# A change to a kernel

A Trainium2 kernel in raw Bass. Each change is traced through the code before it is run; then its result is given, and at the end why.

## The inputs

From the reference program:

~~~python
kernel_name = 'mk_metaformer_d2_conv_nchw256_r2_0f2673'
~~~

The reference program's inputs, by name, type and shape:

~~~text
x: float32 [2, 128, 48, 48]
L0_conv_qkv_w: float32 [384]
L0_conv_qkv_b: float32 [384]
L0_conv_out_w: float32 [128, 128]
L0_conv_pos_table: float32 [225, 8]
L0_ffn_router_w: float32 [8, 128]
L0_ffn_w1: float32 [8, 128, 128]
L0_ffn_b1: float32 [8, 128]
L0_ffn_w2: float32 [8, 128, 128]
L0_ffn_b2: float32 [8, 128]
L1_conv_W1: float32 [1, 1, 9, 1, 1]
L1_conv_W2: float32 [32, 1, 9, 9]
L1_conv_conv1_w: float32 [32, 128]
L1_conv_conv1_b: float32 [32]
L1_conv_conv2_w: float32 [128, 32]
L1_conv_conv2_b: float32 [128]
L1_conv_gn1_g: float32 [32]
L1_conv_gn1_b: float32 [32]
L1_conv_gnm_g: float32 [32]
L1_conv_gnm_b: float32 [32]
L1_conv_gn2_g: float32 [128]
L1_conv_gn2_b: float32 [128]
L1_ffn_gate_w: float32 [128, 16]
L1_ffn_gate_b: float32 [16]
L1_ffn_w1: float32 [16, 128, 256]
L1_ffn_w2: float32 [16, 128, 256]
L1_ffn_w3: float32 [16, 256, 128]
~~~

## The kernel

This version passes the check below. Parts that the changes do not touch are left out, as marked.

~~~python
import concourse.bass as bass
from concourse import mybir
from contextlib import ExitStack
def metaformer_program(nc, x_tok, params, consts, pos_bias, out_wT, conv1_wT, conv2_wT, w2_rows, w1_conv,
                       router_wT, gate_wT, gate_b, moe0_w1, moe0_w2, moe0_b1, moe0_b2, moe1_w12, moe1_w3, out):
    fp32 = mybir.dt.float32
    i32 = mybir.dt.int32
    ALU = mybir.AluOpType
    ACT = mybir.ActivationFunctionType
    AX = mybir.AxisListType.X
    ds = bass.ds
    P = 128
    NB = 2
    IMG = 48
    NT = IMG * IMG
    TT = NT // P
    HEADS, HD, WS, WK = 8, 16, 4, 8
    NW = IMG // WS
    HW_ = NW // 2
    STEPS = 2 * NW
    Q = WS * WS
    KEYS = WK * WK
    GRID = NW + 1
    GROW = GRID * Q
    TG = 3
    NG = TT // TG
    EX = (8, 16)
    RING = 4
# ... lines 29 to 32 left out
    EMAX = max(EX)
    DG = TG * P
    DN = NB * NG * EX[0]
    DLAG, DRING = 4, 5
# ... lines 37 to 39 left out
    HALF = NT // 4 // 2
    KX, KA = 9, 3
    names = {}
    ctx = ExitStack()
    with ctx:
        def sb(name, shape, dt=fp32):
            return ctx.enter_context(nc.sbuf_tensor(name, shape, dt))
        def S(name):
            if name not in names:
                names[name] = ctx.enter_context(nc.semaphore(name))
            return names[name]
        banks = [ctx.enter_context(nc.psum_tensor(f"bank{i}", [P, 512], fp32)) for i in range(8)]
# ... lines 52 to 55 left out
        XT = [sb(f"residual{b}", [P, TT, P]) for b in range(NB)]
        TN = [sb(f"normed{b}", [P, TT, P]) for b in range(NB)]
        QY = [sb(f"qy{b}", [P, NT]) for b in range(NB)]
        big = sb("padded_or_w12", [P, EX[1] * 512 + 4 * RING * P])
        KG = [big[:, b * GRID * GROW:(b + 1) * GRID * GROW].rearrange("p (y n) -> p y n", n=GROW) for b in range(NB)]
# ... lines 61 to 72 left out
        CM = [sb(f"chan_major{b}", [P, NT]) for b in range(NB)]
        o = 2 * HALF
        HC = [sb("conv_mid", [P, 2, HALF]), moe0[:, 0:o].rearrange("p (h n) -> p h n", n=HALF)]
        HP = [sb("conv_padded", [P, CB, CX]), moe0[:, o:o + CB * CX].rearrange("p (a x) -> p a x", x=CX)]
# ... lines 77 to 86 left out
        CON = sb("consts", [P, 5 * P + HEADS // 2 + 2 + 32 + 7 * 32 + EMAX + J + TT + RING])
        IDN, TRI, ONE, G2, G8 = (CON[:, k * P:(k + 1) * P] for k in range(5))
# ... lines 89 to 95 left out
        (QW, QB, KW, KB, VW, VB, C1B, N1G, N1B, NMG, NMB, C2B, N2G, N2B) = (PRM[:, k:k + 1] for k in range(14))
        QS = sb("q_scaled", [P, 2])
# ... lines 98 to 101 left out
        C2W = sb("conv2_w", [P, P])
# ... lines 103 to 106 left out
        RW = [sb("router_w", [P, EX[0]]), sb("gate_w", [P, EX[1]])]
# ... lines 108 to 113 left out
        RT = sb("route", [P, 6, EMAX * TT])
        RS = sb("route_small", [P, 8, EMAX])
# ... lines 116 to 119 left out
        COMB = sb("combine", [P, NG, EX[0], TG])
# ... lines 121 to 136 left out
        XG, YG = ([big[:, o + (2 * k + h) * RING * P:o + (2 * k + h + 1) * RING * P].rearrange("p (r c) -> p r c", c=P)
# ... lines 138 to 141 left out
        GVB = [sb(f"gn_values{b}", [P, 12]) for b in range(NB)]
        def of_step(a, wy, hf):
            return a[:, :].rearrange("p (r w h q) -> p r w h q", w=HW_, h=2, q=Q)[:, wy, :, hf, :]
        def attend(step, n):
            def at(k):
                b, s = divmod(n - k, STEPS)
# ... lines 148 to 182 stand in the diff
            for k, a in enumerate(srcs):
                ins = nc.tensor.transpose(banks[n % 2][:, k * P:(k + 1) * P], a, IDN)
            ins.then_inc(S("t_full"), 1)
        C1 = ((6, 7), (2, 3))
        TAP = ((6, 7), (4, 5))
        UP = ((6, 7), (4, 5, 3, 2))
        HBANK, YBANK, LBANK, XBANK = (2, 3), (4, 5), (7, 2), 6
# ... lines 190 to 197 stand in the diff
            if r == 0 and (not isinstance(j, int) or b or j // RING >= 2):
# ... lines 199 to 206 stand in the diff
                    phases[name](*where)
        def tile_groups(eng, b, step, lag, experts=True):
            E = EX[1]
            words = EPK[b]
            held = eng.alloc_register(name=f"word_before_{eng.engine.name}{b}") if experts else None
# ... lines 212 to 238 left out
        def _(sp):
            for b in range(NB):
                sp.dma_start(XT[b][:, :, :], x_tok[b]).then_inc(S(f"x_in{b}"), 16)
# ... lines 242 to 246 left out
            for dst, src in ((C1W, conv1_wT), (C2W, conv2_wT), (W1C, w1_conv), (RW[0], router_wT), (RW[1], gate_wT), (GB, gate_b)):
                sp.dma_start(dst[:, :], src).then_inc(S("small_in"), 16)
            sp.dma_start(W2R[:, :, :], w2_rows).then_inc(S("small_in"), 16)
# ... lines 250 to 256 left out
            def windows_out(b):
# ... lines 258 to 260 left out
                for k, half, x0, p0, p1 in ((0, 0, 0, 0, P), (1, 0, 8, 0, P // 2), (1, 1, 0, P // 2, P), (2, 1, 4, 0, P)):
                    dst = two[half][:, x0:x0 + (p1 - p0) // Q].rearrange("g x n c -> (x n) g c")
# ... lines 263 to 273 left out
            def values(n):
# ... lines 275 to 282 left out
                for yb in range(2):
                    src = grid(b)[row + yb][hf:hf + NW].rearrange("(n w x) q c -> w (x q) n c", w=2, x=2)
# ... lines 285 to 303 left out
            def moe(b):
# ... lines 305 to 360 left out
        def _(pool):
# ... lines 362 to 371 left out
            for j in range(1, 7):
                nc.gpsimd.tensor_scalar(BND[:, :], DJ[:, 32 * j:32 * j + 32], W1C[:, j + 1:j + 2], None, ALU.mult).then_inc(S("band"), 1)
                pool.wait_ge(S("band"), 2 * j)
                nc.gpsimd.tensor_tensor(BAND[:, :], BAND[:, :], BND[:, :], ALU.add).then_inc(S("band"), 1)
                pool.wait_ge(S("band"), 2 * j + 1)
            for r in range(4):
                blk = TOEP[32 * r:32 * r + 32, KX + KX // 2, 32 * r:32 * r + 32]
                nc.gpsimd.tensor_tensor(blk, blk, BAND[32 * r:32 * r + 32, :], ALU.add).then_inc(S("toeplitz"), 1)
                pool.wait_ge(S("toeplitz"), r + 1)
            def queries(n, b, row):
                if n % STEPS == 0:
                    pool.wait_ge(S("q_ready"), NG * (b + 1))
# ... lines 384 to 394 left out
            def norm(n):
# ... lines 396 to 402 left out
            def att(hf, at):
# ... lines 404 to 406 left out
                if at(2):
                    norm(at(2)[0])
                if at(0):
# ... lines 410 to 423 stand in the diff
                        pool.wait_ge(S(f"gates{k % 3}"), 16 * (k // 3 + 1))
                    nc.gpsimd.tensor_tensor(HB[n % DRING], HB[n % DRING], GB_[k % 3][:, n % 4, :], ALU.mult).then_inc(S("gated"), 1)
            def pad(b):
                if b == 1:
                    pool.wait_ge(S("y_used"), DN)
                    nc.gpsimd.memset(HP[1][:, :, :], 0.0).then_inc(S("pad_zero"), 1)
            def scatter(b):
                pool.wait_ge(S(f"routed{b}"), 1)
                pool.wait_ge(S(f"sorted_zero{b}"), 16 * (J // RING))
                for t in range(TT):
                    for k in range(2):
                        nc.gpsimd.indirect_dma_start(xs_dram[b], bass.IndirectOffsetOnAxis(ap=POS[b][:, k, t:t + 1], axis=0),
                                                     TN[b][:, t, :], None).then_inc(S(f"scattered{b}"), 16)
            def gather(b):
                for h in range(2):
                    pool.wait_ge(S(f"ys_out{h}"), 16 * (b + 1) * through_buffer(h))
                if b == 0:
                    pool.wait_ge(S("gated"), DN)
                for t in range(TT):
                    if b and t % TG == 0:
                        pool.wait_ge(S("out_ready"), t // TG + 1)
                    for k in range(2):
# ... lines 446 to 462 stand in the diff
                    pe.wait_ge(S("biased"), n - 1)
                for w in range(HW_):
                    k0 = (2 * w + hf) * Q
                    for m in (slice(0, P // 2), slice(P // 2, P)):
                        ins = nc.tensor.matmul(banks[2 + hf][m, w * KEYS:(w + 1) * KEYS], QBD[n % 4][m, w, :],
                                               KG[b][m, row:row + 2, k0:k0 + 2 * Q], start=True, stop=True)
# ... lines 469 to 489 left out
            def project(n, b, row):
                r = row + b * NW
                pe.wait_ge(S("o_out"), n + 1)
                if r:
                    pe.wait_ge(S("attn_y"), r)
# ... lines 495 to 498 left out
            def att(hf, at):
# ... lines 500 to 504 left out
                    transposes(at(3)[0])
                if at(-1):
# ... lines 507 to 531 stand in the diff
                    pe.wait_ge(S("comb_out"), b)
# ... lines 533 to 546 stand in the diff
                                     start=True, stop=True).then_inc(S("h_full"), 1)
                def ym(n):
                    gg, e = divmod(n, EX[0])
                    b, g = divmod(gg, NG)
                    acc = banks[YBANK[gg % 2]]
                    pe.wait_ge(S("gated"), n + 1)
                    if e == 0:
                        if g == 0:
                            pe.wait_ge(S(f"comb_rows{b}"), 16)
                        if gg >= 2:
                            pe.wait_ge(S("y_read"), gg - 1)
                        nc.tensor.matmul(acc[:, 0:DG], CMT[b][0:ROWS, g, :], B2D[:, :], start=True, stop=False)
                    for t in range(TG):
# ... lines 560 to 570 stand in the diff
                nc.tensor.matmul(banks[6][:, 0:TT * E], TRI, RT[:, 5, 0:TT * E], start=True, stop=True)
                nc.tensor.matmul(banks[7][:, 0:TT * E], ONE, RT[:, 5, 0:TT * E], start=True, stop=True).then_inc(S("prefix"), 1)
            def moe(b):
# ... lines 574 to 580 stand in the diff
                        pe.wait_ge(S(f"xs_in{h}"), (j - RING * h) * (16 // (2 * RING)) + 16 * (1 + b * through_buffer(h)))
                    if not isinstance(j, int) or b or j >= 2:
                        pe.wait_ge(S("xt_out"), j - 1 + b * J)
                    nc.tensor.transpose(banks[r % 2][:, 0:P], XS[h * RING + r], IDN).then_inc(S("x_transposed"), 1)
                def hid(j, r):
                    pe.wait_ge(S("xt_out"), j + 1 + b * J)
                    pe.wait_ge(S("w12_copied"), j + 1 + b * J)
                    if not isinstance(j, int) or b or j >= 2:
                        pe.wait_ge(S("hid1"), j - 1 + b * J)
                    for a in range(4):
                        ins = nc.tensor.matmul(banks[2 + r % 2][:, a * P:(a + 1) * P], W12S[r][:, a, :], XTS[r][:, :], start=True, stop=True)
                    ins.then_inc(S("h_full1"), 1)
                def ym(j, r, e):
                    if isinstance(j, int) and j == 0 and b == 0:
                        pe.wait_ge(S("routed1"), 1)
                    pe.wait_ge(S("hid1"), j + 1 + b * J)
                    if not isinstance(j, int) or b or j >= 2:
                        pe.wait_ge(S("y_ready"), j - 1 + b * J)
                    for a in range(2):
                        ins = nc.tensor.matmul(banks[6 + r % 2][:, 0:P], HID[r][:, a * P:(a + 1) * P], W3[:, ds(e, 1), a, :],
                                               start=(a == 0), stop=(a == 1))
                    ins.then_inc(S("y_full1"), 1)
                def step(j, r, h, expert, load):
# ... lines 604 to 606 left out
                    if ok(2):
                        hid(j - 2, (r + 2) % RING)
                    if r == 0:
                        load()
# ... lines 611 to 627 stand in the diff
                    pe.wait_ge(S("gelu"), DN)
                xin = QY[b][:, :].rearrange("p (n y x) -> p n y x", y=WS, x=WS)
                for hh in range(2):
                    for r in range(4):
# ... lines 632 to 638 stand in the diff
                    if b == 0:
# ... lines 640 to 693 stand in the diff
                if n >= 2:
                    act.wait_ge(S("probs"), n - 1)
# ... lines 696 to 707 left out
            def o_out(n, b, row):
# ... lines 709 to 712 left out
                nc.scalar.activation(OS[row % 2][:, :, hf].rearrange("p a w q -> p w a q"), banks[6 + hf][:, 0:192].rearrange("p (w a q) -> p w a q", a=2, q=Q),
                                     ACT.Identity, bias=VB, scale=VW).then_inc(S("o_out"), 1)
            def y_out(b, row):
                act.wait_ge(S("projected"), row + 1 + b * NW)
                nc.scalar.activation(QY[b][:, :].rearrange("p (r w h q) -> p r w h q", w=HW_, h=2, q=Q)[:, row].rearrange("p w h q -> p h w q"),
                                     banks[1][:, 0:NW * Q].rearrange("p (h w q) -> p h w q", h=2, q=Q), ACT.Copy).then_inc(S("attn_y"), 1)
            def att(hf, at):
# ... lines 720 to 722 left out
                    o_out(*at(5))
                if at(3):
# ... lines 725 to 739 stand in the diff
                    e = n % EX[0]
                    nc.scalar.activation(HB[n % DRING], banks[HBANK[n % 2]][:, 0:DG], ACT.Gelu, bias=B1C[:, e:e + 1]).then_inc(S("gelu"), 1)
            def moe(b):
                def xt(j, r):
# ... lines 744 to 746 left out
                    nc.scalar.activation(XTS[r][:, :], banks[r % 2][:, 0:P], ACT.Copy).then_inc(S("xt_out"), 1)
# ... lines 748 to 752 left out
                def tail(j, r, h):
                    act.wait_ge(S("y_full1"), j + 1 + b * J)
                    ys_free(act, b, j, r, h)
                    nc.scalar.activation(YS[h * RING + r], banks[6 + r % 2][:, 0:P], ACT.Copy).then_inc(S("y_ready"), 1)
                def step(j, r, h, expert, load):
                    ok = lambda k: not isinstance(j, int) or 0 <= j - k < J
                    if ok(0):
                        xt(j, r)
                    if ok(2):
                        nonlin(j - 2, (r + 2) % RING)
# ... lines 763 to 806 stand in the diff
            def link(ins):
                chain[0] += 1
                ins.then_inc(S("dve_chain"), 1)
                dve.wait_ge(S("dve_chain"), chain[0])
            tt, ts = nc.vector.tensor_tensor, nc.vector.tensor_scalar
            def tile_stats(b, g):
                for t in range(g * TG, (g + 1) * TG):
# ... lines 814 to 820 stand in the diff
                link(tt(LNV[:, 2, :], ve, vo, ALU.add))
                ts(LNV[:, 0, :], LNV[:, 0, :], 0.5, None, ALU.mult)
# ... lines 823 to 829 stand in the diff
                for t in range(TT):
# ... lines 831 to 837 stand in the diff
                    ts(QS[:, 0:1], QW, HD ** -0.5, None, ALU.mult)
                    ts(QS[:, 1:2], QB, HD ** -0.5, None, ALU.mult).then_inc(S("q_scaled"), 1)
                    for a in range(2):
                        ins = ts(OWP[:, a, :], OWT[:, :], PAR[:, a:a + 1], None, ALU.mult)
# ... lines 842 to 850 stand in the diff
                    nc.vector.tensor_copy(rows[:, NW], rows[:, NW - 1, WS - 1:WS].broadcast_to([P, WS, GRID, WS])).then_inc(S("edge"), 1)
            def three(ap):
                return ap.rearrange("p (w k) -> p w k", k=KEYS)
            def top(n):
# ... lines 855 to 858 left out
                tt(three(SB_[hf]), three(banks[2 + hf][:, 0:W]), BIAS[:, :].unsqueeze(1).broadcast_to([P, HW_, KEYS]), ALU.add).then_inc(S("biased"), 1)
                dve.wait_ge(S("biased"), n + 1)
                nc.vector.tensor_reduce(MXS[:, hf, :], three(SB_[hf]), AX, ALU.max).then_inc(S("maxed"), 1)
            def sums(n):
                hf = n % 2
                dve.wait_ge(S("exps"), n + 1)
                nc.vector.tensor_reduce(RSM[:, hf, :], three(PE_[hf]), AX, ALU.add).then_inc(S("summed"), 1)
# ... lines 866 to 869 left out
            def att(hf, at):
                if at(0):
# ... lines 872 to 888 stand in the diff
                        lambda v: v.unsqueeze(2).broadcast_to([P, TT, E]), lambda v: v.unsqueeze(1).broadcast_to([P, TT, E]))
            def choose(l, b):
                E, n = EX[l], l * NB + b
                c = TT * E
                row, v, over_e, over_t = route_views(l)
                dve.wait_ge(S("logits"), n + 1)
# ... lines 895 to 899 left out
                tt(row(0), lg, over_e(v[0]), ALU.subtract).then_inc(S("logit_shift"), 1)
                dve.wait_ge(S("logit_exp"), n + 1)
# ... lines 902 to 912 left out
                if l:
                    tt(row(5), row(2), row(3), ALU.add).then_inc(S("chosen"), 1)
# ... lines 915 to 920 left out
                if l == 0:
# ... lines 922 to 924 left out
                    parts = [RT[:, k, 0:c].rearrange("p (g t e) -> p g t e", e=E, t=TG) for k in range(2)]
                    tt(COMB[:, :, :, :].rearrange("p g e t -> p g t e"), parts[0], parts[1], ALU.add).then_inc(S("comb_set"), 1)
            def comb_rows(b):
                dve.wait_ge(S("comb_t"), b + 1)
                if b:
                    dve.wait_ge(S("comb_stored0"), 32)
# ... lines 931 to 944 stand in the diff
                if g:
                    dve.wait_ge(S("y_read"), gg)
                    tile_stats(b, g - 1)
                if g == NG - 1:
                    dve.wait_ge(S("y_read"), gg + 1)
                    tile_stats(b, g)
            def slots(b):
                l, E = 1, EX[1]
# ... lines 953 to 957 left out
                nc.vector.memset(RT[:, 1, 0:c], 1.0).then_inc(S("dve_chain"), 1)
# ... lines 959 to 991 left out
            def moe(b):
# ... lines 993 to 997 left out
                def first(j, r):
# ... lines 999 to 1001 left out
                    tt(HID[r][:, :], SG[r % 2][:, :], banks[2 + r % 2][:, 256:512], ALU.mult).then_inc(S("hid1"), 1)
                def step(j, r, h, expert, load):
# ... lines 1004 to 1014 left out
            def combine(b):
                for g in range(NG):
                    for part in range(g, g + (2 if g == NG - 1 else 1)):
                        tiles = [t for t in range(g * TG, (g + 1) * TG) if gather_part(t) == part]
                        dve.wait_ge(S(f"gathered{part}"), 16 * 2 * len(tiles) * (b + 1))
                        for k in range(2):
                            for t in tiles:
                                ins = nc.vector.scalar_tensor_tensor(XT[b][:, t, :], G[k][:, t, :], GATE[b][:, k, t:t + 1], XT[b][:, t, :], ALU.mult, ALU.add)
                            if k == 0:
# ... lines 1024 to 1030 stand in the diff
                link(nc.vector.bn_aggr(gv[:, 2:4], GST[:, 0:len(chunks), :]))
                ts(gv[:, 0:1], gv[:, 2:3], 1.0, None, ALU.mult)
                link(tt(gv[:, 4:5], gv[:, 2:3], gv[:, 2:3], ALU.mult))
                tt(gv[:, 1:2], gv[:, 4:5], gv[:, 3:4], ALU.add).then_inc(S("gn_in"), 1)
                dve.wait_ge(S("gn_sum"), n + 1)
                nc.vector.tensor_copy(gv[:, 2:4], gn_cols(ph)).then_inc(S("gn_read"), 1)
# ... lines 1037 to 1039 left out
                ts(gv[:, 5:6], gv[:, 5:6], 1e-5, None, ALU.add).then_inc(S("gn_var"), 1)
# ... lines 1041 to 1044 left out
                tt(gv[:, 8:9], beta, gv[:, 10:11], ALU.subtract).then_inc(S("gn_coef"), 1)
            def conv1(b):
                dve.wait_ge(S("hc_ready"), 2 * (b + 1))
                gn(("XC", b), [HC[b][:, hh, :] for hh in range(2)], N1G, N1B)
            def conv_mid(b):
                dve.wait_ge(S("conv2"), b + 1)
                dve.wait_ge(S("hp_ready"), b + 1)
                gn(("XM", b), [banks[TAP[b][hh]][:, 0:HALF] for hh in range(2)], NMG, NMB)
            def conv2(b):
# ... lines 1054 to 1073 stand in the diff
    p = np.arange(P)
    j = np.arange(7)[:, None, None] + 1
    d = ((p[None, :, None] % 32) - np.arange(32)[None, None, :] + 4 == j)
    cols = [np.eye(P), p[:, None] < p[None, :], np.ones((P, P)),
# ... lines 1078 to 1083 left out
def kernel(**inputs):
# ... lines 1085 to 1089 left out
    P = 128
# ... lines 1091 to 1097 left out
    index = ((qi - 4 * ky - ty + 7) * 15 + (qj - 4 * kx - tx + 7)).reshape(16, 64)
# ... lines 1099 to 1129 left out
~~~

## The check

Each version is built for the chip and then run in the instruction-level simulator with its race detector on. The run must end, and the outputs must be finite and agree with the reference within bounds. A version can fail by a data race, a semaphore race, a deadlock, NaN or inf, wrong values, a read of memory that it has not written, or a refusal by the build. The simulator fills memory that was never written with NaN and refuses most reads of bytes that still belong to an earlier tile.

## Change 1, to the kernel above

~~~diff
--- before.py
+++ after.py
@@ -148,35 +148,64 @@
                 return (n - k, b, s // 2) if 0 <= b < NB else None
             step(n % 2, at)
         block = ctx.enter_context(nc.Block())
-        order = ([("LNA", b) for b in range(NB)] + [("A", n) for n in range(NB * STEPS + 8)] +
-                 [("YA", 0), ("LR", 0, 0), ("RT", 0, 0), ("D", 0, 4), ("RC", 0, 0), ("RX", 0), ("YA", 1), ("LR", 0, 1),
-                  ("D", 4, 14), ("RT", 0, 1), ("D", 14, 24), ("RC", 0, 1), ("D", 24, 32), ("RX", 1), ("D", 32, DN + DLAG)] +
-                 [("XL", 0), ("XC", 0), ("XT", 0, 0, 1), ("XL", 1), ("XM", 0), ("XC", 1), ("XU", 0), ("XT", 1, 0, 1 / 6), ("XZ", 0),
-                  ("XT", 1, 1 / 6, 4 / 9), ("LR", 1, 0), ("RT", 1, 0), ("RC", 1, 0), ("XT", 1, 4 / 9, 1), ("XM", 1), ("RS", 0),
-                  ("XU", 1), ("XZ", 1), ("LR", 1, 1), ("RT", 1, 1), ("RC", 1, 1), ("RS", 1)] +
-                 [("M", b) for b in range(NB)] + [("F", b) for b in range(NB)])
-        group_base, n_groups = {}, 0
-        for ph in order:
-            if ph[0] in ("LNA", "YA", "RT", "XL", "XZ"):
-                group_base[ph] = n_groups
-                n_groups += NG
-        lns = [ph for ph in order if ph[0] in ("LNA", "LR", "XL")]
-        gns = [ph for ph in order if ph[0] in ("XC", "XM", "XU")]
-        normed_by = {("LNA", b): ("LNA", b) for b in range(NB)} | {("XL", b): ("XL", b) for b in range(NB)} | {
-            ("RT", l, b): ("LR", l, b) for l in range(2) for b in range(NB)}
+        def groups(kind, *where):
+            return [(kind, *where, g) for g in range(NG)]
+        def spread(first, last, pieces):
+            marks = {}
+            for n, *some in pieces:
+                marks.setdefault(n, []).extend(some)
+            assert all(first <= n < last for n in marks)
+            for n in range(first, last):
+                yield ("D", n)
+                yield from marks.get(n, ())
+        def every(start, step, pieces):
+            return [(start + int(k * step), piece) for k, piece in enumerate(pieces)]
+        def taps(b, first, last):
+            return [("XT", b, m, min(m + 3, last)) for m in range(first, last, 3)]
+        def conv_head(b):
+            return [("XC", b), ("XCE", b), ("GN", "XC", b), ("GS", "XC", b), ("GQ", "XC", b), ("XCH", b)]
+        def routing(l, b):
+            return [("LN", "LR", l, b), ("SQ", "LR", l, b), *groups("RT", l, b)]
+        half = DN // 2
+        order = [("LN", "LNA", 0), ("SQ", "LNA", 0), *groups("LNA", 0), ("LN", "LNA", 1), ("SQ", "LNA", 1), *groups("LNA", 1), ("EDGE",),
+                 *[("A", n) for n in range(NB * STEPS + 8)],
+                 *groups("YA", 0), *routing(0, 0), *groups("AN", "LR", 0, 0)]
+        order += spread(0, 4, [])
+        order += [("RC", 0, 0), ("RE", 0, 0), ("RX", 0), *groups("YA", 1), ("LN", "LR", 0, 1)]
+        order += spread(4, half + DLAG, [
+            (7, ("SQ", "LR", 0, 1)), *every(10, 1, groups("RT", 0, 1)), *every(12, 4, groups("AN", "LR", 0, 1)),
+            (17, ("RC", 0, 1)), (19, ("RE", 0, 1)), (33, ("RX", 1))])
+        order += [("LN", "XL", 0)]
+        order += spread(half + DLAG, DN + DLAG, [
+            (55, ("SQ", "XL", 0)), *every(58, 1, groups("XG", 0)), *every(60, 3, groups("AN", "XL", 0)),
+            (65, ("XC", 0)), (66, ("XCE", 0), ("GN", "XC", 0)), (69, ("GS", "XC", 0)), (71, ("GQ", "XC", 0)), (73, ("XCH", 0)),
+            *every(75, 1, taps(0, 0, 54)), (93, ("GN", "XM", 0)), (95, ("GS", "XM", 0)), (97, ("GQ", "XM", 0)), (98, ("XMH", 0))])
+        order += [("LN", "XL", 1), *[("XU", 0, n) for n in range(8)], ("GN", "XU", 0), ("GS", "XU", 0), ("GQ", "XU", 0), ("SQ", "XL", 1),
+                  *groups("XUH", 0), *groups("XG", 1), ("XC", 1), ("XCE", 1), ("GN", "XC", 1), ("GS", "XC", 1), ("GQ", "XC", 1), ("XCH", 1),
+                  *taps(1, 0, 9), *groups("AN", "XL", 0)[:0], *groups("XZ", 0), *groups("AN", "XL", 1), *taps(1, 9, 24),
+                  *routing(1, 0), *taps(1, 24, 36), ("RC", 1, 0), ("RE", 1, 0), *taps(1, 36, 54), ("RS", 0),
+                  ("GN", "XM", 1), ("GS", "XM", 1), ("GQ", "XM", 1), ("XMH", 1), *[("XU", 1, n) for n in range(8)],
+                  ("GN", "XU", 1), ("GS", "XU", 1), ("GQ", "XU", 1), *groups("XUH", 1), *groups("XZ", 1),
+                  *routing(1, 1), ("RC", 1, 1), ("RE", 1, 1), ("RS", 1),
+                  *[("M", b) for b in range(NB)], *[("F", b) for b in range(NB)]]
+        group_no = {ph: k for k, ph in enumerate(ph for ph in order if ph[0] in ("LNA", "YA", "RT", "XG", "XZ"))}
+        lns = [ph[1:] for ph in order if ph[0] == "LN"]
+        gns = [ph[1:] for ph in order if ph[0] == "GN"]
+        normed_by = {"LNA": ("LNA",), "XG": ("XL",), "RT": ("LR",)}
         def t_wait_full(eng, n):
             eng.wait_ge(S("t_full"), n + 1)
         def t_wait_read(eng, n):
             eng.wait_ge(S(f"t_read{n % 2}"), n // 2 + 1)
-        def t_wait_all_read(eng, ph):
-            last = group_base[ph] + NG - 1
-            t_wait_read(eng, last - 1)
-            t_wait_read(eng, last)
+        def t_wait_all_read(eng, *ph):
+            last = [group_no[(*ph, g)] for g in range(NG)]
+            for parity in range(2):
+                t_wait_read(eng, max(n for n in last if n % 2 == parity))
         def t_read(ins, n):
             ins.then_inc(S(f"t_read{n % 2}"), 1)
-        def normed_group(pe, ph, b, g):
-            pe.wait_ge(S("ln_done"), lns.index(normed_by[ph]) * NG + g + 1)
-            pe_group(pe, group_base[ph] + g, [TN[b][:, g * TG + k, :] for k in range(TG)])
+        def normed_group(pe, *ph):
+            kind, *where, b, g = ph
+            pe.wait_ge(S("ln_done"), lns.index((*normed_by[kind], *where, b)) * NG + g + 1)
+            pe_group(pe, group_no[ph], [TN[b][:, g * TG + k, :] for k in range(TG)])
         def pe_group(pe, n, srcs):
             if n >= 2:
                 t_wait_read(pe, n - 2)
@@ -190,8 +219,6 @@
         def gn_cols(ph):
             name, b = ph
             return banks[{"XC": C1, "XM": TAP, "XU": UP}[name][b][0]][:, DG:DG + 2]
-        def ln_no(ph):
-            return lns.index(ph) + 1
         def through_buffer(h):
             return (J // RING + 1 - h) // 2
         def ys_free(eng, b, j, r, h):
@@ -199,8 +226,6 @@
                 eng.wait_ge(S(f"ys_out{h}"), (j - RING * h) * (16 // (2 * RING)) + 16 * b * through_buffer(h))
         def gather_part(t):
             return t // TG if t < TT - 1 else NG
-        def gn_no(ph):
-            return gns.index(ph)
         def run(**phases):
             for name, *where in order:
                 if name in phases:
@@ -410,14 +435,13 @@
                     shift(at(0)[0])
                 if at(-2):
                     queries(*at(-2))
-            def add_normed(ph, b):
-                pool.wait_ge(S("ln_done"), ln_no(ph) * NG)
-                nc.gpsimd.tensor_tensor(XT[b][:, :, :], XT[b][:, :, :], TN[b][:, :, :], ALU.add).then_inc(S(f"normed_added{b}"), 1)
-            def residual(l, b):
-                if l == 0:
-                    add_normed(("LR", 0, b), b)
-            def dense(first, last):
-                for n in range(first, min(last, DN)):
+            def add_normed(*ph):
+                *ln, g = ph
+                b, tiles = ln[-1], slice(g * TG, (g + 1) * TG)
+                pool.wait_ge(S("ln_done"), lns.index(tuple(ln)) * NG + g + 1)
+                nc.gpsimd.tensor_tensor(XT[b][:, tiles, :], XT[b][:, tiles, :], TN[b][:, tiles, :], ALU.add).then_inc(S(f"normed_added{b}"), 1)
+            def dense(n):
+                if n < DN:
                     k = n // 4
                     pool.wait_ge(S("gelu"), n + 1)
                     if n % 4 == 0:
@@ -446,17 +470,14 @@
                         nc.gpsimd.indirect_dma_start(G[k][:, t, :], None, ys_dram[b],
                                                      bass.IndirectOffsetOnAxis(ap=POS[b][:, k, t:t + 1], axis=0)
                                                      ).then_inc(S(f"gathered{gather_part(t)}"), 16)
-            run(A=lambda n: attend(att, n), LR=residual, D=dense, XL=lambda b: add_normed(("XL", b), b), XC=pad, RS=scatter, F=gather)
+            run(A=lambda n: attend(att, n), AN=add_normed, D=dense, XC=pad, RS=scatter, F=gather)
         @block.tensor
         def _(pe):
-            def lna(b):
-                for g in range(NG):
-                    normed_group(pe, ("LNA", b), b, g)
             def scores(n, b, row):
                 hf = n % 2
                 if n == 0:
                     for k in range(NB):
-                        t_wait_all_read(pe, ("LNA", k))
+                        t_wait_all_read(pe, "LNA", k)
                 pe.wait_ge(S("edge"), b + 1)
                 pe.wait_ge(S("qbd"), n + 1)
                 if n >= 2:
@@ -507,25 +528,27 @@
                     scores(*at(-1))
                 if at(4):
                     weigh(at(4)[0])
-            def attended(b):
-                for g in range(NG):
-                    if g == 0:
-                        pe.wait_ge(S("attn_y"), NB * NW)
-                    pe_group(pe, group_base[("YA", b)] + g, [QY[b][:, (g * TG + k) * P:(g * TG + k + 1) * P] for k in range(TG)])
-            def route_a(l, b):
-                E, base = EX[l], group_base[("RT", l, b)]
-                if l == 0 and b == 0:
-                    pe.wait_ge(S("small_in"), 16 * 7)
-                elif l == 0:
-                    pe.wait_ge(S("logit_shift"), 1)
-                for g in range(NG + 1):
-                    if g < NG:
-                        normed_group(pe, ("RT", l, b), b, g)
-                    if g:
-                        t_wait_read(pe, base + g - 1)
-                        for t in range((g - 1) * TG, g * TG):
-                            ins = nc.tensor.matmul(banks[LBANK[l]][:, t * E:(t + 1) * E], CM[b][:, t * P:(t + 1) * P], RW[l][:, :], start=True, stop=True)
-                ins.then_inc(S("logits"), 1)
+            def attended(b, g):
+                if g == 0:
+                    pe.wait_ge(S("attn_y"), NB * NW)
+                pe_group(pe, group_no[("YA", b, g)], [QY[b][:, (g * TG + k) * P:(g * TG + k + 1) * P] for k in range(TG)])
+            def route_a(l, b, g):
+                E = EX[l]
+                if g == 0:
+                    if l == 0 and b == 0:
+                        pe.wait_ge(S("small_in"), 16 * 7)
+                    elif l == 0:
+                        pe.wait_ge(S("logit_shift"), 1)
+                def logits(g):
+                    t_wait_read(pe, group_no[("RT", l, b, g)])
+                    for t in range(g * TG, (g + 1) * TG):
+                        ins = nc.tensor.matmul(banks[LBANK[l]][:, t * E:(t + 1) * E], CM[b][:, t * P:(t + 1) * P], RW[l][:, :], start=True, stop=True)
+                    return ins
+                normed_group(pe, "RT", l, b, g)
+                if g:
+                    logits(g - 1)
+                if g == NG - 1:
+                    logits(g).then_inc(S("logits"), 1)
             def comb_rows(b):
                 pe.wait_ge(S("comb_set"), b + 1)
                 if b:
@@ -533,14 +556,14 @@
                 c = COMB[:, :, :, :].rearrange("p g e t -> p (g e t)")
                 nc.tensor.transpose(banks[XBANK][:, 0:P], c[:, 0:P], IDN)
                 nc.tensor.transpose(banks[XBANK][0:NG * ROWS - P, P:2 * P], c[:, P:NG * ROWS], IDN).then_inc(S("comb_t"), 1)
-            def dense(first, last):
+            def dense(n):
                 def hid(n):
                     b, m = divmod(n, NG * EX[0])
                     g, e = divmod(m, EX[0])
                     if n == 0:
                         pe.wait_ge(S("moe0_in"), 64)
                     if e == 0:
-                        t_wait_read(pe, group_base[("RT", 0, b)] + g)
+                        t_wait_read(pe, group_no[("RT", 0, b, g)])
                     if n >= 2:
                         pe.wait_ge(S("gelu"), n - 1)
                     nc.tensor.matmul(banks[HBANK[n % 2]][:, 0:DG], W1E[:, e, :], CM[b][:, g * DG:(g + 1) * DG],
@@ -560,11 +583,10 @@
                         ins = nc.tensor.matmul(acc[:, t * P:(t + 1) * P], HB[n % DRING][:, t * P:(t + 1) * P], W2E[:, e, :],
                                                start=False, stop=(e == EX[0] - 1 and t == TG - 1))
                     ins.then_inc(S("y_used"), 1)
-                for n in range(first, last):
-                    if n < DN:
-                        hid(n)
-                    if n >= DLAG:
-                        ym(n - DLAG)
+                if n < DN:
+                    hid(n)
+                if n >= DLAG:
+                    ym(n - DLAG)
             def route_b(b):
                 E = EX[1]
                 pe.wait_ge(S("chosen"), b + 1)
@@ -574,7 +596,7 @@
                 if b == 0:
                     pe.wait_ge(S("moe1_in"), 32)
                     for k in range(NB):
-                        t_wait_all_read(pe, ("RT", 1, k))
+                        t_wait_all_read(pe, "RT", 1, k)
                 pe.wait_ge(S(f"experts{b}"), 1)
                 def tx(j, r, h):
                     if r == 0:
@@ -611,17 +633,14 @@
                     if ok(4):
                         ym(j - 4, r, expert(4))
                 tile_groups(pe, b, step, 4)
-            def conv_norm(b):
-                for g in range(NG):
-                    normed_group(pe, ("XL", b), b, g)
-            def group_stats(mat, ph):
-                b, n = ph[1], gn_no(ph)
+            def group_stats(name, b):
+                n, mat = gns.index((name, b)), G8 if name == "XU" else G2
                 if n:
                     pe.wait_ge(S("gn_read"), n)
                 pe.wait_ge(S("gn_in"), n + 1)
-                nc.tensor.matmul(gn_cols(ph), mat, GVB[b][:, 0:2], start=True, stop=True).then_inc(S("gn_sum"), 1)
+                nc.tensor.matmul(gn_cols((name, b)), mat, GVB[b][:, 0:2], start=True, stop=True).then_inc(S("gn_sum"), 1)
             def conv1(b):
-                t_wait_all_read(pe, ("XL", b))
+                t_wait_all_read(pe, "XG", b)
                 if b == 0:
                     pe.wait_ge(S("comb_out"), NB)
                 else:
@@ -632,7 +651,6 @@
                         ins = nc.tensor.matmul(banks[C1[b][hh]][32 * r:32 * r + 32, 0:HALF], C1W[:, :],
                                                xin[:, hh * NW * NW // 2:(hh + 1) * NW * NW // 2, r, :], start=True, stop=True)
                 ins.then_inc(S("conv1"), 1)
-                group_stats(G2, ("XC", b))
             def taps(b, first, last):
                 if first == 0:
                     pe.wait_ge(S("hp_ready"), b + 1)
@@ -640,54 +658,47 @@
                         pe.wait_ge(S("toeplitz"), 4)
                     else:
                         pe.wait_ge(S("y_read"), NB * NG)
-                count = 2 * KA * KX
-                for m in range(round(first * count), round(last * count)):
+                for m in range(first, last):
                     hh, n = divmod(m, KA * KX)
                     a, kx = divmod(n, KX)
                     ins = nc.tensor.matmul(banks[TAP[b][hh]][:, 0:HALF], TOEP[:, n, :],
                                            HP[b][:, hh * NW // 2 + a:hh * NW // 2 + a + NW // 2, kx:kx + IMG],
                                            start=(n == 0), stop=(n == KA * KX - 1))
-                if last == 1:
+                if last == 2 * KA * KX:
                     ins.then_inc(S("conv2"), 1)
-            def conv2(b):
-                pe.wait_ge(S("z_ready"), b + 1)
+            def conv2(b, n):
                 k = len(UP[b])
-                for n in range(8):
-                    r, hh = divmod(n, 2)
-                    if n >= k:
-                        pe.wait_ge(S("up_out"), b * 8 + n - k + 1)
-                    elif n == 0 and b:
+                r, hh = divmod(n, 2)
+                if n == 0:
+                    pe.wait_ge(S("z_ready"), b + 1)
+                    if b:
                         pe.wait_ge(S("up_out"), 8 * b)
-                    nc.tensor.matmul(banks[UP[b][n % k]][:, 0:HALF], C2W[32 * r:32 * r + 32, :], HC[b][32 * r:32 * r + 32, hh, :],
-                                     start=True, stop=True).then_inc(S("up"), 1)
-                group_stats(G8, ("XU", b))
-            def conv_sum(b):
-                pe.wait_ge(S("z3_ready"), b + 1)
-                for g in range(NG):
-                    pe_group(pe, group_base[("XZ", b)] + g, [QY[b][:, (g * TG + k) * P:(g * TG + k + 1) * P] for k in range(TG)])
-            run(LNA=lna, A=lambda n: attend(att, n), YA=attended, RT=route_a, RX=comb_rows, D=dense, RS=route_b, M=moe, XL=conv_norm, XC=conv1, XT=taps,
-                XM=lambda b: group_stats(G2, ("XM", b)), XU=conv2, XZ=conv_sum)
+                if n >= k:
+                    pe.wait_ge(S("up_out"), b * 8 + n - k + 1)
+                nc.tensor.matmul(banks[UP[b][n % k]][:, 0:HALF], C2W[32 * r:32 * r + 32, :], HC[b][32 * r:32 * r + 32, hh, :],
+                                 start=True, stop=True).then_inc(S("up"), 1)
+            def conv_sum(b, g):
+                pe.wait_ge(S("z3_ready"), b * NG + g + 1)
+                pe_group(pe, group_no[("XZ", b, g)], [QY[b][:, (g * TG + k) * P:(g * TG + k + 1) * P] for k in range(TG)])
+            run(LNA=lambda *w: normed_group(pe, "LNA", *w), A=lambda n: attend(att, n), YA=attended, RT=route_a, RX=comb_rows, D=dense, RS=route_b, M=moe,
+                XG=lambda *w: normed_group(pe, "XG", *w), XC=conv1, XT=taps, GS=group_stats, XU=conv2, XZ=conv_sum)
         @block.scalar
         def _(act):
-            def sqrt_of(ph):
-                act.wait_ge(S("ln_var"), ln_no(ph))
+            def sqrt_of(*ph):
+                act.wait_ge(S("ln_var"), lns.index(ph) + 1)
                 nc.scalar.activation(LNV[:, 4, :], LNV[:, 3, :], ACT.Sqrt).then_inc(S("ln_std"), 1)
-            def evac(ph, dst):
-                for g in range(NG):
-                    n = group_base[ph] + g
-                    t_wait_full(act, n)
-                    t_read(nc.scalar.activation(dst[:, g * TG * P:(g + 1) * TG * P], banks[n % 2][:, 0:TG * P], ACT.Copy), n)
-            def lna(b):
-                sqrt_of(("LNA", b))
-                if b == 0:
+            def evac(dst, *ph):
+                n, g = group_no[ph], ph[-1]
+                t_wait_full(act, n)
+                t_read(nc.scalar.activation(dst[:, g * TG * P:(g + 1) * TG * P], banks[n % 2][:, 0:TG * P], ACT.Copy), n)
+            def lna(b, g):
+                if b == 0 and g == 0:
                     act.wait_ge(S("q_scaled"), 1)
-                for g in range(NG):
-                    n = group_base[("LNA", b)] + g
-                    t_wait_full(act, n)
-                    src = banks[n % 2][:, 0:TG * P]
-                    nc.scalar.activation(QY[b][:, g * TG * P:(g + 1) * TG * P], src, ACT.Identity, bias=QS[:, 1:2], scale=QS[:, 0:1]).then_inc(S("q_ready"), 1)
-                    ins = nc.scalar.activation(KG[b][:, 2 * g:2 * g + 2, 0:NW * Q], src.rearrange("p (v n) -> p v n", v=2), ACT.Identity, bias=KB, scale=KW)
-                    t_read(ins, n)
+                n = group_no[("LNA", b, g)]
+                t_wait_full(act, n)
+                src = banks[n % 2][:, 0:TG * P]
+                nc.scalar.activation(QY[b][:, g * TG * P:(g + 1) * TG * P], src, ACT.Identity, bias=QS[:, 1:2], scale=QS[:, 0:1]).then_inc(S("q_ready"), 1)
+                t_read(nc.scalar.activation(KG[b][:, 2 * g:2 * g + 2, 0:NW * Q], src.rearrange("p (v n) -> p v n", v=2), ACT.Identity, bias=KB, scale=KW), n)
             def expo(n):
                 hf = n % 2
                 act.wait_ge(S("shifted"), n + 1)
@@ -725,15 +736,11 @@
                     outs(at(3)[0])
                 if hf == 0 and at(8):
                     y_out(*at(8)[1:])
-            def route_a(l, b):
-                if l == 1:
-                    act.wait_ge(S("z3_ready"), b + 1)
-                evac(("RT", l, b), CM[b])
             def logit_exp(l, b):
                 act.wait_ge(S("logit_shift"), l * NB + b + 1)
                 nc.scalar.activation(RT[:, 1, 0:TT * EX[l]], RT[:, 0, 0:TT * EX[l]], ACT.Exp).then_inc(S("logit_exp"), 1)
-            def dense(first, last):
-                for n in range(first, min(last, DN)):
+            def dense(n):
+                if n < DN:
                     act.wait_ge(S("h_full"), n + 1)
                     if n >= DRING:
                         act.wait_ge(S("y_used"), n - DRING + 1)
@@ -763,44 +770,49 @@
                     if ok(4):
                         tail(j - 4, r, 1 - h)
                 tile_groups(act, b, step, 4, experts=False)
-            def conv_norm(b):
-                sqrt_of(("XL", b))
-                evac(("XL", b), QY[b])
-            def gn_sqrt(ph):
-                gv, n = GVB[ph[1]], gn_no(ph)
+            def gn_sqrt(name, b):
+                gv, n = GVB[b], gns.index((name, b))
                 act.wait_ge(S("gn_var"), n + 1)
                 nc.scalar.activation(gv[:, 6:7], gv[:, 5:6], ACT.Sqrt).then_inc(S("gn_std"), 1)
-                act.wait_ge(S("gn_coef"), n + 1)
-                return {"bias": gv[:, 8:9], "scale": gv[:, 7:8]}
+            def gn_coef(name, b):
+                act.wait_ge(S("gn_coef"), gns.index((name, b)) + 1)
+                return {"bias": GVB[b][:, 8:9], "scale": GVB[b][:, 7:8]}
             def conv1(b):
                 act.wait_ge(S("conv1"), b + 1)
                 if b == 1:
                     act.wait_ge(S("y_used"), DN)
                 for hh in range(2):
                     nc.scalar.activation(HC[b][:, hh, :], banks[C1[b][hh]][:, 0:HALF], ACT.Identity, bias=C1B).then_inc(S("hc_ready"), 1)
-                norm = gn_sqrt(("XC", b))
+            def conv_padded(b):
+                norm = gn_coef("XC", b)
                 act.wait_ge(S("pad_zero"), b + 1)
                 for hh in range(2):
                     ins = nc.scalar.activation(HP[b][:, 1 + hh * NW // 2:1 + (hh + 1) * NW // 2, 4:4 + IMG],
                                                HC[b][:, hh, :].rearrange("p (a x) -> p a x", x=IMG), ACT.Identity, **norm)
                 ins.then_inc(S("hp_ready"), 1)
             def conv_mid(b):
-                norm = gn_sqrt(("XM", b))
+                norm = gn_coef("XM", b)
                 for hh in range(2):
                     ins = nc.scalar.activation(HC[b][:, hh, :], banks[TAP[b][hh]][:, 0:HALF], ACT.Relu, **norm)
                 ins.then_inc(S("z_ready"), 1)
-            def conv2(b):
+            def conv2(b, n):
                 cm = CM[b][:, :].rearrange("p (n y x) -> p n y x", y=WS, x=WS)
-                for n in range(8):
-                    r, hh = divmod(n, 2)
-                    act.wait_ge(S("up"), b * 8 + n + 1)
-                    nc.scalar.activation(cm[:, hh * NW * NW // 2:(hh + 1) * NW * NW // 2, r, :],
-                                         banks[UP[b][n % len(UP[b])]][:, 0:HALF].rearrange("p (n x) -> p n x", x=WS),
-                                         ACT.Identity, bias=C2B).then_inc(S("up_out"), 1)
-                nc.scalar.activation(QY[b][:, :], CM[b][:, :], ACT.Relu, **gn_sqrt(("XU", b))).then_inc(S("z3_ready"), 1)
+                r, hh = divmod(n, 2)
+                act.wait_ge(S("up"), b * 8 + n + 1)
+                nc.scalar.activation(cm[:, hh * NW * NW // 2:(hh + 1) * NW * NW // 2, r, :],
+                                     banks[UP[b][n % len(UP[b])]][:, 0:HALF].rearrange("p (n x) -> p n x", x=WS),
+                                     ACT.Identity, bias=C2B).then_inc(S("up_out"), 1)
+            def conv_out(b, g):
+                norm = gn_coef("XU", b)
+                cols = slice(g * DG, (g + 1) * DG)
+                nc.scalar.activation(QY[b][:, cols], CM[b][:, cols], ACT.Relu, **norm).then_inc(S("z3_ready"), 1)
+            def route_a(l, b, g):
+                if l == 1:
+                    act.wait_ge(S("z3_ready"), (b + 1) * NG)
+                evac(CM[b], "RT", l, b, g)
             act.wait_ge(S("consts_in"), 64)
-            run(LNA=lna, A=lambda n: attend(att, n), LR=lambda l, b: sqrt_of(("LR", l, b)), RT=route_a, RC=logit_exp, D=dense, M=moe,
-                XL=conv_norm, XC=conv1, XM=conv_mid, XU=conv2)
+            run(SQ=sqrt_of, LNA=lna, A=lambda n: attend(att, n), RT=route_a, RE=logit_exp, D=dense, M=moe,
+                XG=lambda b, g: evac(QY[b], "XG", b, g), XCE=conv1, GQ=gn_sqrt, XCH=conv_padded, XMH=conv_mid, XU=conv2, XUH=conv_out)
         @block.vector
         def _(dve):
             chain = [0]
@@ -814,7 +826,10 @@
                     ins = nc.vector.bn_stats(STT[b][:, t, :], XT[b][:, t, :])
                 if g == NG - 1:
                     link(ins)
-            def layer_norm(ph, b, eps):
+            def layer_norm(*ph):
+                b, eps = ph[-1], 1e-5 if ph[0] == "LR" else 1e-6
+                if ph[0] == "LNA":
+                    first_stats(b)
                 me, ve, mo, vo = (STT[b][:, :, k] for k in (1, 2, 4, 5))
                 tt(LNV[:, 0, :], me, mo, ALU.add)
                 tt(LNV[:, 1, :], me, mo, ALU.subtract)
@@ -823,7 +838,7 @@
                 link(tt(LNV[:, 1, :], LNV[:, 1, :], LNV[:, 1, :], ALU.mult))
                 link(nc.vector.scalar_tensor_tensor(LNV[:, 3, :], LNV[:, 1, :], float(P // 4), LNV[:, 2, :], ALU.mult, ALU.add))
                 ts(LNV[:, 3, :], LNV[:, 3, :], 1.0 / P, eps, ALU.mult, ALU.add).then_inc(S("ln_var"), 1)
-                dve.wait_ge(S("ln_std"), ln_no(ph))
+                dve.wait_ge(S("ln_std"), lns.index(ph) + 1)
                 if ph == ("LR", 0, b):
                     dve.wait_ge(S(f"window_rows{b}"), 64)
                 link(nc.vector.reciprocal(LNV[:, 5, :], LNV[:, 4, :]))
@@ -831,7 +846,7 @@
                     ins = ts(TN[b][:, t, :], XT[b][:, t, :], LNV[:, 0, t:t + 1], LNV[:, 5, t:t + 1], ALU.subtract, ALU.mult)
                     if t % TG == TG - 1:
                         ins.then_inc(S("ln_done"), 1)
-            def lna(b):
+            def first_stats(b):
                 dve.wait_ge(S(f"x_in{b}"), 16)
                 if b == 0:
                     dve.wait_ge(S("consts_in"), 64)
@@ -842,9 +857,9 @@
                     link(ins)
                 for g in range(NG):
                     tile_stats(b, g)
-                layer_norm(("LNA", b), b, 1e-6)
-                for k in range(NB if b == NB - 1 else 0):
-                    t_wait_all_read(dve, ("LNA", k))
+            def edges():
+                for k in range(NB):
+                    t_wait_all_read(dve, "LNA", k)
                     right = KG[k].rearrange("p y (x a e) -> p x y a e", a=WS, e=WS)
                     link(nc.vector.tensor_copy(right[:, NW, 0:NW], right[:, NW - 1, 0:NW, :, WS - 1:WS].broadcast_to([P, NW, WS, WS])))
                     rows = KG[k].rearrange("p y (x a e) -> p y a x e", a=WS, e=WS)
@@ -872,17 +887,14 @@
                     top(at(0)[0])
                 if at(1):
                     sums(at(1)[0])
-            def attended(b):
-                for g in range(NG):
-                    m = group_base[("YA", b)] + g
-                    t_wait_full(dve, m)
-                    xt = XT[b][:, g * TG:(g + 1) * TG, :]
-                    t_read(tt(xt, xt, banks[m % 2][:, 0:TG * P].rearrange("p (t c) -> p t c", c=P), ALU.add), m)
-                    if g:
-                        t_wait_read(dve, m - 1)
-                        tile_stats(b, g - 1)
+            def add_group(m, b, g):
+                t_wait_full(dve, m)
+                xt = XT[b][:, g * TG:(g + 1) * TG, :]
+                t_read(tt(xt, xt, banks[m % 2][:, 0:TG * P].rearrange("p (t c) -> p t c", c=P), ALU.add), m)
                 t_wait_read(dve, m)
-                tile_stats(b, NG - 1)
+                tile_stats(b, g)
+            def attended(b, g):
+                add_group(group_no[("YA", b, g)], b, g)
             def route_views(l):
                 E = EX[l]
                 return (lambda k: RT[:, k, 0:TT * E].rearrange("p (t e) -> p t e", e=E), [RV[:, k, :] for k in range(4)],
@@ -931,14 +943,13 @@
                 n = NG * ROWS - P
                 nc.vector.tensor_copy(CMS[:, 0:P], banks[XBANK][:, 0:P])
                 nc.vector.tensor_copy(CMS[0:n, P:2 * P], banks[XBANK][0:n, P:2 * P]).then_inc(S("comb_out"), 1)
-            def dense(first, last):
-                for n in range(max(first, DLAG), last):
-                    if (n - DLAG) % EX[0] == EX[0] - 1:
-                        added((n - DLAG) // EX[0])
+            def dense(n):
+                if n >= DLAG and (n - DLAG) % EX[0] == EX[0] - 1:
+                    added((n - DLAG) // EX[0])
             def added(gg):
                 b, g = divmod(gg, NG)
                 if g == 0:
-                    dve.wait_ge(S(f"normed_added{b}"), 1)
+                    dve.wait_ge(S(f"normed_added{b}"), NG)
                 dve.wait_ge(S("y_used"), EX[0] * (gg + 1))
                 xt = XT[b][:, g * TG:(g + 1) * TG, :]
                 tt(xt, xt, banks[YBANK[gg % 2]][:, 0:DG].rearrange("p (t c) -> p t c", c=P), ALU.add).then_inc(S("y_read"), 1)
@@ -1024,7 +1035,7 @@
                                 link(ins)
                     ins.then_inc(S("out_ready"), 1)
             def gn(ph, chunks, gamma, beta):
-                gv, n = GVB[ph[1]], gn_no(ph)
+                gv, n = GVB[ph[1]], gns.index(ph)
                 for k, a in enumerate(chunks):
                     ins = nc.vector.bn_stats(GST[:, k, :], a)
                 link(ins)
@@ -1054,20 +1065,14 @@
                 dve.wait_ge(S("z_ready"), b + 1)
                 dve.wait_ge(S("up_out"), 8 * (b + 1))
                 gn(("XU", b), [CM[b][:, k * NT // 6:(k + 1) * NT // 6] for k in range(6)], N2G, N2B)
-            def conv_sum(b):
-                dve.wait_ge(S(f"normed_added{b}"), 2)
-                for g in range(NG):
-                    m = group_base[("XZ", b)] + g
-                    t_wait_full(dve, m)
-                    xt = XT[b][:, g * TG:(g + 1) * TG, :]
-                    t_read(tt(xt, xt, banks[m % 2][:, 0:TG * P].rearrange("p (t c) -> p t c", c=P), ALU.add), m)
-                    if g:
-                        t_wait_read(dve, m - 1)
-                        tile_stats(b, g - 1)
-                t_wait_read(dve, m)
-                tile_stats(b, NG - 1)
-            run(LNA=lna, A=lambda n: attend(att, n), YA=attended, LR=lambda l, b: layer_norm(("LR", l, b), b, 1e-5), RC=choose, RX=comb_rows, D=dense,
-                RS=slots, M=moe, XL=lambda b: layer_norm(("XL", b), b, 1e-6), XC=conv1, XM=conv_mid, XU=conv2, XZ=conv_sum, F=combine)
+            def conv_sum(b, g):
+                if g == 0:
+                    dve.wait_ge(S(f"normed_added{b}"), 2 * NG)
+                add_group(group_no[("XZ", b, g)], b, g)
+            def group_norm(name, b):
+                {"XC": conv1, "XM": conv_mid, "XU": conv2}[name](b)
+            run(LN=layer_norm, EDGE=edges, A=lambda n: attend(att, n), YA=attended, RC=choose, RX=comb_rows, D=dense, RS=slots, M=moe,
+                GN=group_norm, XZ=conv_sum, F=combine)
 def constants():
     import numpy as np
     P, E, J, TT = 128, 16, 52, 18
~~~

### Trace

1. The diff, in order.
   - `order` becomes a fine-grained list: `LN`/`SQ` split the layer norms, `GN`/`GS`/`GQ` split the group norms, and `spread` weaves image 0's conv into the dense experts.
   - `group_base` becomes `group_no` (transpose banks 0 and 1, `t_read0/1`). `lns` and `gns` are rebuilt.
   - Pool: `add_normed` per group of three tiles, NG increments of `normed_added{b}`. `dense(n)` handles one step.
   - PE: per-group `attended`, `route_a`, `conv_sum`. Taps are integer ranges, `conv2(b, n)` is one matmul, and `group_stats` is its own phase.
   - Act: `sqrt_of`, `gn_sqrt`, `gn_coef`, `conv_padded`, `conv_mid`, `conv2`, `conv_out` are separated. `z3_ready` counts NG per image.
   - DVE: `layer_norm` includes `first_stats` for LNA, `edges` is separate, and `add_group` waits for its own read. The waits on `normed_added` become NG and 2*NG.

2. Constants. NT = 2304, TT = 18, NG = 6, DN = 2*6*8 = 96, half = 48, half+DLAG = 52, DN+DLAG = 100. `taps(0, 0, 54)` gives 18 pieces, at D 75 to 92. All marks lie inside their ranges: 7 to 33 in 4..51, and 55 to 98 in 52..99. The assert holds.

3. Transpose groups. LNA, YA, RT, XG and XZ come in runs of six, in the same order on PE and on the reader. `pe_group` waits for the read of n-2 before it writes bank n%2. A DVE read of group n and an Act read of group n+2 therefore cannot swap their increments of `t_read{n%2}`. Closed by `t_wait_read(pe, n - 2)`.

4. `add_normed`. Can Pool change XT tiles that DVE still reads? It waits `ln_done >= index*NG + g + 1`, incremented by the third `ts` of group g. Vector is a strict FIFO, so the earlier two tiles of the group precede it. `added` for g == 0 waits NG and `conv_sum` waits 2*NG. AN XL 0 runs at D 60 to 75, after `added(5)` at D 51. The counts match NG increments per norm.

5. Does DVE stalling in LN LR 0 1 (before D 4) stop the dense pipeline? It needs Act's SQ after D 7. PE up to D 7 issues `ym(0..3)`, gg = 0, with no `y_read` wait. RC 0 1 at D 17 needs RE at D 19. PE's `ym(15)` is in gg = 1, again without that wait. `ym(16)` at D 20 needs `y_read >= 1`, given at D 11. No cycle.

6. LN XL 0 sits before D 52, with SQ at D 55. `ym(48)` (gg = 6) needs `y_read >= 5`, while `added(5)` at D 51 has brought it to 6. `ym(56)` at D 60 needs 6. No cycle.

7. GN XC 0 at D 66 holds DVE until Act's GQ after D 71. In that span `ym(64)` at D 68 (gg = 8) needs `y_read >= 7`, which `added(6)` at D 59 supplied. `added(7)` falls at D 67 on DVE, and `ym(72)` at D 76 needs 8, later than the release. Act's gelu(71) needs `y_used >= 67`, reachable. PE's GS after D 69 waits only `gn_in`. This passes through.

8. GN XM 0 at D 93 needs `conv2`, given by the last taps at D 92, then GS at D 95 and GQ at D 97. `ym(88)` at D 92 needs `y_read >= 10`, and `added(9)` was at D 83. XMH at D 98 follows. Also free of a cycle.

9. Banks for image 0's conv are 6 and 7. The dense experts use 2, 3, 4 and 5, and transposes use 0 and 1. The users of 6 and 7 after the attention (`comb_rows`, the l = 0 logits) are covered by PE's `comb_out >= NB`, since DVE runs RC 0 1 before RX 1. The statistics go to columns 384:386, past HALF = 288. Taps wait `hp_ready`, which follows `gn_coef` and so `gn_read`. Whether the left-out views (HB, GB_) share bytes with QY[0] is not printed, so it is left unjudged.

10. After D 99 the list reads: `("LN", "XL", 1)`, eight `("XU", 0, n)`, `("GN", "XU", 0), ("GS", "XU", 0), ("GQ", "XU", 0), ("SQ", "XL", 1)`. `run` keeps this order on each engine. Can LN XL 1 finish before GN XU 0 is needed?
    - `lns` is LNA 0, LNA 1, LR 0 0, LR 0 1, XL 0, XL 1, so XL 1 has index 5. After `ln_var`, DVE executes `dve.wait_ge(S("ln_std"), lns.index(ph) + 1)`, that is >= 6. Act has issued five SQ phases, so `ln_std` is 5. Only SQ XL 1 makes it 6.
    - Act after D 99 runs the eight XU evacuations, which PE feeds through `up` (`z_ready` is 1 after XMH), then GQ XU 0: `act.wait_ge(S("gn_var"), n + 1)`. `gns` is XC 0, XM 0, XU 0, so n = 2 and the wait is >= 3.
    - `gn_var` is incremented by the `ts(... 1e-5 ...)` line in DVE's `gn`, once per call. Two calls have run, so it is 2. The third is GN XU 0, which stands behind LN XL 1 on DVE.
    - PE reaches GS XU 0 and waits `gn_in >= 3`, also from that third call.

11. Does another increment break the cycle? `ln_std` is raised only in `sqrt_of`, on Act and behind GQ. The printed `gn_var` increment is only in `gn`. DVE holds 5 < 6 and Act holds 2 < 3. In the old order, `sqrt_of(("XL", 1))` was the first act of XL 1 on Act, and XU 0 came later on both engines. The new list puts SQ XL 1 behind GQ XU 0 while LN XL 1 stays ahead of GN XU 0.

12. Remaining places. `z3_ready` counts: `conv_sum` waits b*6+g+1 and RT l = 1 waits (b+1)*6, both matching six `conv_out` increments. The routing tails place LN immediately before SQ with no group norm between them. In the XC 1, XM 1 and XU 1 sequences, GN, GS and GQ stand together.

13. Weighing. The wait cycle between Vector (`ln_std` >= 6) and Scalar (`gn_var` >= 3) follows from program order on two in-order queues, so it holds on every schedule. It comes after the dense phase, and nothing printed before it shows a race or a bad value. The forecast is a hang just past the dense experts, with PE stalled on `gn_in` and Pool soon behind.

Verdict before the run: it deadlocks (chance of passing: 3 in 100).

### Result

The version deadlocked.

~~~text
DeadlockException: Deadlock detected!
simulate(): machine quiescent with 39 timeline(s) still parked — deadlock:
  core 0 I-1202: parked on SemWait { wait: SyncWait { sync_type: semaphore, id: 106, ant_name: Some("ln_done"), wait_mode: sem_ge_imm, wait_value: Some(31), wait_reg: None }, receive_overhead_ns: 35 }
  core 0 I-427: parked on SemWait { wait: SyncWait { sync_type: semaphore, id: 132, ant_name: Some("scattered0"), wait_mode: sem_ge_imm, wait_value: Some(576), wait_reg: None }, receive_overhead_ns: 0 }
  core 0 I-4390: parked on SemWait { wait: SyncWait { sync_type: semaphore, id: 181, ant_name: Some("gn_in"), wait_mode: sem_ge_imm, wait_value: Some(3), wait_reg: None }, receive_overhead_ns: 29 }
  core 0 I-6976: parked on SemWait { wait: SyncWait { sync_type: semaphore, id: 205, ant_name: Some("gn_var"), wait_mode: sem_ge_imm, wait_value: Some(3), wait_reg: None }, receive_overhead_ns: 8 }
[cut]
~~~

## Trying a fix

Steps 10 and 11 found it. `gn_var` >= 3 is Scalar in `GQ XU 0`, `gn_in` >= 3 is PE in `GS XU 0`, and `ln_done` >= 31 is Pool's first `AN XL 1`. Vector's `ln_std` >= 6 is not in the cut message. `SQ XL 1` must precede `GQ XU 0`.

~~~diff
--- before.py
+++ after.py
@@ -181,5 +181,5 @@
             (65, ("XC", 0)), (66, ("XCE", 0), ("GN", "XC", 0)), (69, ("GS", "XC", 0)), (71, ("GQ", "XC", 0)), (73, ("XCH", 0)),
             *every(75, 1, taps(0, 0, 54)), (93, ("GN", "XM", 0)), (95, ("GS", "XM", 0)), (97, ("GQ", "XM", 0)), (98, ("XMH", 0))])
-        order += [("LN", "XL", 1), *[("XU", 0, n) for n in range(8)], ("GN", "XU", 0), ("GS", "XU", 0), ("GQ", "XU", 0), ("SQ", "XL", 1),
+        order += [("LN", "XL", 1), *[("XU", 0, n) for n in range(8)], ("SQ", "XL", 1), ("GN", "XU", 0), ("GS", "XU", 0), ("GQ", "XU", 0),
                   *groups("XUH", 0), *groups("XG", 1), ("XC", 1), ("XCE", 1), ("GN", "XC", 1), ("GS", "XC", 1), ("GQ", "XC", 1), ("XCH", 1),
                   *taps(1, 0, 9), *groups("AN", "XL", 0)[:0], *groups("XZ", 0), *groups("AN", "XL", 1), *taps(1, 9, 24),
~~~

Scalar evacuates the eight XU results, raises `ln_std` to 6 and only then waits for `gn_var`. Vector finishes `LN XL 1`, reaches `GN XU 0` and raises `gn_in`, so PE and Scalar go on. `lns`, `gns` and `group_no` keep their numbers, and `LNV` is still guarded by `ln_var` and `ln_std`. The risk is a second fault the hang hid: the later interleaving, or left-out views sharing bytes with `QY[0]`, written during the dense phase. Chance of passing: 79 in 100.

The patched version passed the check.

The pass confirms that raising `ln_std` to 6 ahead of `GQ XU 0` ends the cycle, and no second fault showed in the simulator; the patched version was not run on a chip. The patch cures the fault and keeps the split phases. It gives up having Scalar's square root of XL 1 behind the group norm's. `("SQ", "XL", 1)` directly behind its norm, before the eight XU steps, would also break the cycle. The "must" before the patch holds only while `LN XL 1` stands ahead of `GN XU 0`: moving `("LN", "XL", 1)` to directly before `("SQ", "XL", 1)`, behind the group norm, would break the cycle too. That last alternative was not run.

## Why change 1 failed

The rule comes from the kernel's code: each engine runs its phases in `order`'s sequence, so a phase that answers a blocking wait may not stand behind a phase that needs the blocked engine's later work. Before the change `conv_norm` on Scalar began with `sqrt_of(("XL", b))`, and `("XL", 1)` stood before `("XU", 0)` in the list of every engine.

A chip would hang too: the Trainium skill's page on debugging hangs names an unsatisfiable set of semaphore waits as a cause. That run was not made.

The trace in hindsight. The forecast was right. Step 10 decided it, by walking Vector and Scalar past the dense steps; step 11 excluded any other increment. The `y_read` and `y_used` thresholds in steps 5 to 8 that were recounted agree with the code. The pass shows no further cycle after the dense phase in the patched version. Step 9 left the views behind `HB` and `GB_` unjudged because those lines are left out; the pass of the patched version, which does not touch them, settles that doubt for the simulator only.

To carry over. When one phase is split into request, answer and use phases on different in-order queues, check for each pair that the answering phase does not stand behind any phase that waits, directly or through a third engine, for work that follows the first request's blocking wait; compute the semaphore thresholds of both waits at that point.
